# A change to a kernel

A Trainium2 kernel in raw Bass. Each change is traced through the code before it is run; then its result is given, and at the end why.

## The kernel

This version passes the check below.

~~~python
from contextlib import ExitStack
import concourse.bass as bass
from concourse import mybir
F32 = mybir.dt.float32
F32R = mybir.dt.float32r
I32 = mybir.dt.int32
U32 = mybir.dt.uint32
ALU = mybir.AluOpType
ACT = mybir.ActivationFunctionType
P = 128
N_FIELDS = 32
QUAD = P // N_FIELDS
PICKS = 4
FPU = 4
SPG = P // FPU
BLOCK = 64
GROUP = 256
def dlrm_tower(nc, index_t, base_t, pick_ids, pick_tables, dense_t, table, w1_t, b1_t, w2, b2_t, w3_t, out):
    D = table.shape[1]
    ND = dense_t.shape[1]
    H1, H2 = w2.shape
    HALVES = D // P
    UNITS = (N_FIELDS - PICKS) // FPU
    SUBS = BLOCK // SPG
    GATHERS = UNITS * SUBS
    BLOCKS = index_t.shape[1] // GATHERS
    FQ, TQ = BLOCK // QUAD, P // QUAD
    TILES = BLOCKS // 2
    BPG = GROUP // BLOCK
    JOBS = pick_ids.shape[0]
    M1C, M2C = H1 // P, H2 // P
    KC = N_FIELDS // QUAD
    V = pick_tables[0].shape[0]
    VC = 8
    VP = V // VC
    ROWS, COLS = 8, 3
    PIECES = VC * D // 512
    assert HALVES == 2 and ND <= N_FIELDS and VP * VC == V and VP <= P and JOBS == PICKS * BLOCKS // BPG
    with ExitStack() as ctx:
        def sb(name, shape, dt=F32):
            return ctx.enter_context(nc.sbuf_tensor(name, shape, dt))
        def pb(name, shape):
            return ctx.enter_context(nc.psum_tensor(name, shape, F32))
        def sem(name):
            return ctx.enter_context(nc.semaphore(name))
        raw = sb("raw", [P, BLOCKS, GATHERS], U32)
        base = sb("base", [P, GATHERS], U32)
        index = sb("index", [P, BLOCKS, GATHERS], U32)
        rows = [sb(f"rows{r}", [P, SUBS, D]) for r in range(ROWS)]
        cols = [sb(f"cols{r}", [P, HALVES, BLOCK, N_FIELDS]) for r in range(COLS)]
        stage = [sb(f"stage{g}", [P, HALVES, GROUP, PICKS]) for g in range(2)]
        pairs = [sb(f"pairs{p}", [P, KC, P]) for p in range(2)]
        hidden1 = sb("hidden1", [P, M1C, P])
        hidden2 = sb("hidden2", [P, M2C, P])
        score = sb("score", [1, 2, P])
        w1_sb = sb("w1_sb", [P, KC, H1])
        w2_sb = sb("w2_sb", [P, M1C, H2])
        w3_sb = sb("w3_sb", [P, M2C])
        b1_sb = sb("b1_sb", [P, M1C])
        b2_sb = sb("b2_sb", [P, M2C])
        identity = sb("identity", [P, P])
        minus_identity = sb("minus_identity", [P, P], F32R)
        row_number = sb("row_number", [VP, VC])
        pick_id = sb("pick_id", [JOBS, GROUP], I32)
        pick_id_f = sb("pick_id_f", [JOBS, GROUP])
        one_hot = [sb(f"one_hot{k}", [VP, VC, GROUP], F32R) for k in range(2)]
        table_raw = [flat[0:VP, :].rearrange("p (c d) -> p c d", c=VC) for flat in
                     [stage[g][:, :, :, :].rearrange("p h s j -> p (h s j)") for g in range(2)] +
                     [cols[COLS - 1][:, h, :, :].rearrange("p s f -> p (s f)") for h in range(HALVES)]]
        table_hi = sb("table_hi", [VP, PICKS, VC, D], F32R)
        table_lo = sb("table_lo", [VP, PICKS, VC, D], F32R)
        ps_turn = [pb(f"ps_turn{k}", [P, HALVES, BLOCK, FPU]) for k in range(2)]
        ps_gram = [pb(f"ps_gram{k}", [P, FQ, N_FIELDS]) for k in range(2)]
        ps_l1 = pb("ps_l1", [P, M1C, P])
        ps_l23 = pb("ps_l23", [P, 512])
        ps_pick = pb("ps_pick", [P, HALVES, GROUP])
        ps_ids = pb("ps_ids", [P, 512])
        ps_low = [ps_l1[0:VP, :, :].rearrange("p m b -> p (m b)"), ps_l23[0:VP, :]]
        index_loaded = [sem(f"index_loaded{i}") for i in range(2)]
        index_ready = sem("index_ready")
        gathered = [sem(f"gathered{r}") for r in range(ROWS)]
        transposed, cols_ready = sem("transposed"), sem("cols_ready")
        gram_done, pairs_ready = sem("gram_done"), sem("pairs_ready")
        pairs_zeroed = sem("pairs_zeroed")
        dense_loaded = [sem(f"dense_loaded{p}") for p in range(2)]
        identity_zeroed, identity_ready, minus_ready = sem("identity_zeroed"), sem("identity_ready"), sem("minus_ready")
        numbers_ready = sem("numbers_ready")
        w1_loaded, w_loaded = sem("w1_loaded"), sem("w_loaded")
        ids_loaded, ids_ready, ids_spread = sem("ids_loaded"), sem("ids_ready"), sem("ids_spread")
        table_loaded = [sem(f"table_loaded{j}") for j in range(PICKS)]
        hi_ready, low_done, lo_ready = sem("hi_ready"), sem("low_done"), sem("lo_ready")
        one_hot_ready, picked = sem("one_hot_ready"), sem("picked")
        stage_ready, picks_placed = sem("stage_ready"), sem("picks_placed")
        l1_done, hidden1_ready = sem("l1_done"), sem("hidden1_ready")
        l2_done, hidden2_ready = sem("l2_done"), sem("hidden2_ready")
        l3_done, score_ready = sem("l3_done"), sem("score_ready")
        stored = [sem(f"stored{p}") for p in range(2)]
        block = ctx.enter_context(nc.Block())
        @block.sync
        def _(sp):
            sp.dma_start(base[:, :], base_t).then_inc(index_loaded[0], 16)
            index_v = index_t.rearrange("p (t g) -> p t g", t=BLOCKS)
            sp.dma_start(raw[:, 0:1, :], index_v[:, 0:1, :]).then_inc(index_loaded[0], 16)
            sp.dma_start(raw[:, 1:BLOCKS, :], index_v[:, 1:BLOCKS, :]).then_inc(index_loaded[1], 16)
            sp.dma_start(pick_id[:, :], pick_ids).then_inc(ids_loaded, 16)
            def load_table(j):
                sp.dma_start(table_raw[j], pick_tables[j].rearrange("(p c) d -> p c d", c=VC)
                             ).then_inc(table_loaded[j], 16)
            def load_dense(n):
                sp.dma_start(pairs[n % 2][0:ND, 0, :], dense_t[n]).then_inc(dense_loaded[n % 2], 16)
            for j in range(PICKS):
                load_table(j)
            sp.wait_ge(pairs_zeroed, 2)
            load_dense(0)
            load_dense(1)
            sp.dma_start(w1_sb[:, :, :], w1_t).then_inc(w1_loaded, 16)
            sp.dma_start(b1_sb[:, :], b1_t).then_inc(w_loaded, 16)
            sp.dma_start(b2_sb[:, :], b2_t).then_inc(w_loaded, 16)
            sp.dma_start(w3_sb[:, :], w3_t).then_inc(w_loaded, 16)
            sp.dma_start(w2_sb[:, :, :], w2.rearrange("(m p) n -> p m n", p=P)).then_inc(w_loaded, 16)
            for n in range(TILES):
                if n + 2 < TILES:
                    sp.wait_ge(l1_done, n + 1)
                    load_dense(n + 2)
                sp.wait_ge(score_ready, n + 1)
                sp.dma_start(out[n:n + 1, :], score[:, n % 2, :]).then_inc(stored[n % 2], 16)
            for p in range(2):
                sp.wait_ge(stored[p], 16 * (TILES // 2))
        @block.gpsimd
        def _(pool):
            pool.memset(identity[:, :], 0.0).then_inc(identity_zeroed, 1)
            pool.iota(row_number[:, :], [[1, VC]], base=0, channel_multiplier=VC,
                      allow_small_or_imprecise_dtypes=True).then_inc(numbers_ready, 1)
            pool.wait_ge(identity_zeroed, 1)
            pool.affine_select(out=identity[:, :], in_=identity[:, :], compare_op=ALU.not_equal, fill=1.0,
                               base=0, pattern=[[-1, P]], channel_multiplier=1).then_inc(identity_ready, 1)
            pool.wait_ge(index_ready, 1)
            for t in range(BLOCKS):
                if t == 1:
                    pool.wait_ge(index_ready, 2)
                for u in range(UNITS):
                    x = UNITS * t + u
                    if x >= ROWS:
                        pool.wait_ge(transposed, x - ROWS + 1)
                    for k in range(SUBS):
                        pool.indirect_dma_start(
                            out=rows[x % ROWS][:, k, :], out_offset=None, in_=table,
                            in_offset=bass.IndirectOffsetOnAxis(ap=index[:, t, SUBS * u + k:SUBS * u + k + 1], axis=0),
                        ).then_inc(gathered[x % ROWS], 16)
        @block.tensor
        def _(pe):
            def transposes(x):
                pe.wait_ge(gathered[x % ROWS], 16 * SUBS * (x // ROWS + 1))
                if x >= 2:
                    pe.wait_ge(cols_ready, x - 1)
                for h in range(HALVES):
                    for k in range(SUBS):
                        last = pe.transpose(ps_turn[x % 2][:, h, SPG * k:SPG * (k + 1), :],
                                            rows[x % ROWS][:, k, h * P:(h + 1) * P], identity[:, :])
                last.then_inc(transposed, 1)
            def split_table(j):
                pe.wait_ge(hi_ready, j + 1)
                raw_v = table_raw[j].rearrange("p c d -> p (c d)")
                hi_v = table_hi[:, j, :, :].rearrange("p c d -> p (c d)")
                for i in range(PIECES):
                    x = PIECES * j + i
                    if x >= 2:
                        pe.wait_ge(lo_ready, x - 1)
                    pe.matmul(ps_low[x % 2], identity[0:VP, 0:VP], raw_v[:, 512 * i:512 * (i + 1)],
                              start=True, stop=False)
                    pe.matmul(ps_low[x % 2], minus_identity[0:VP, 0:VP], hi_v[:, 512 * i:512 * (i + 1)],
                              start=False, stop=True).then_inc(low_done, 1)
            def spread_ids(q):
                pe.matmul(ps_ids[0:VP, 0:GROUP], identity[0:JOBS, q:q + 1].broadcast_to([JOBS, VP]), pick_id_f[:, :],
                          start=True, stop=True).then_inc(ids_spread, 1)
            def pick(q, h):
                j = q % PICKS
                if h == 0:
                    pe.wait_ge(one_hot_ready, q + 1)
                    if q + 1 < JOBS:
                        spread_ids(q + 1)
                    if q < PICKS:
                        pe.wait_ge(lo_ready, PIECES * (j + 1))
                    if q >= 1:
                        pe.wait_ge(stage_ready, q)
                for c in range(VC):
                    pe.matmul(ps_pick[:, h, :], table_hi[:, j, c, h * P:(h + 1) * P], one_hot[q % 2][:, c, :],
                              start=(c == 0), stop=False)
                    last = pe.matmul(ps_pick[:, h, :], table_lo[:, j, c, h * P:(h + 1) * P], one_hot[q % 2][:, c, :],
                                     start=False, stop=(c == VC - 1))
                if h == HALVES - 1:
                    last.then_inc(picked, 1)
            def gram(b, part):
                if part == 0:
                    pe.wait_ge(cols_ready, UNITS * (b + 1))
                    pe.wait_ge(picks_placed, b + 1)
                    if b >= 2:
                        pe.wait_ge(pairs_ready, b - 1)
                for g in range(FQ // 2 * part, FQ // 2 * (part + 1)):
                    for h in range(HALVES):
                        for j in range(QUAD):
                            x = cols[b % COLS][:, h, QUAD * g + j, :]
                            last = pe.matmul(ps_gram[b % 2][N_FIELDS * j:N_FIELDS * (j + 1), g, :],
                                             x, x, start=(h == 0), stop=(h == HALVES - 1))
                if part == 1:
                    last.then_inc(gram_done, 1)
            def layer1(n):
                pe.wait_ge(pairs_ready, 2 * (n + 1))
                pe.wait_ge(dense_loaded[n % 2], 16 * (n // 2 + 1))
                if n == 0:
                    pe.wait_ge(w1_loaded, 16)
                else:
                    pe.wait_ge(hidden1_ready, n)
                for m in range(M1C):
                    for c in range(KC):
                        last = pe.matmul(ps_l1[:, m, :], w1_sb[:, c, m * P:(m + 1) * P], pairs[n % 2][:, c, :],
                                         start=(c == 0), stop=(c == KC - 1))
                last.then_inc(l1_done, 1)
            def layer2(n):
                pe.wait_ge(hidden1_ready, n + 1)
                if n == 0:
                    pe.wait_ge(w_loaded, 64)
                else:
                    pe.wait_ge(score_ready, n)
                for m in range(M2C):
                    for c in range(M1C):
                        last = pe.matmul(ps_l23[:, m * P:(m + 1) * P], w2_sb[:, c, m * P:(m + 1) * P],
                                         hidden1[:, c, :], start=(c == 0), stop=(c == M1C - 1))
                last.then_inc(l2_done, 1)
            def layer3(n):
                pe.wait_ge(hidden2_ready, n + 1)
                for m in range(M2C):
                    last = pe.matmul(ps_l23[0:1, H2:H2 + P], w3_sb[:, m:m + 1], hidden2[:, m, :],
                                     start=(m == 0), stop=(m == M2C - 1))
                last.then_inc(l3_done, 1)
            pe.wait_ge(identity_ready, 1)
            pe.wait_ge(ids_ready, 1)
            spread_ids(0)
            pe.wait_ge(minus_ready, 1)
            for t in range(BLOCKS):
                for u in range(UNITS):
                    transposes(UNITS * t + u)
                    if t == 0 and u >= UNITS - PICKS:
                        split_table(u - (UNITS - PICKS))
                    if t == 1 and u < PICKS:
                        pick(u, 0)
                        pick(u, 1)
                    if t == 2 and u == 0:
                        gram(0, 0)
                        gram(0, 1)
                    if t >= 2 and u in (1, 2):
                        gram(t - 1, u - 1)
                    if t >= 3 and t % 2 == 1:
                        if u == 1:
                            layer2((t - 3) // 2)
                        if u == 3:
                            layer3((t - 3) // 2)
                    q = PICKS + 2 * ((t - 1) // 2)
                    if 1 <= t and q < JOBS:
                        if t % 2 == 1 and u >= 4:
                            pick(q + (u - 4) // 2, (u - 4) % 2)
                        if t % 2 == 0 and u == 3:
                            pick(q + 1, 1)
                    if t >= 2 and t % 2 == 0 and u == 6:
                        layer1((t - 2) // 2)
            gram(BLOCKS - 1, 0)
            gram(BLOCKS - 1, 1)
            layer1(TILES - 1)
            layer2(TILES - 1)
            layer3(TILES - 1)
        @block.scalar
        def _(act):
            def evacuate(t, u):
                x = UNITS * t + u
                act.wait_ge(transposed, x + 1)
                if u == 0 and t >= COLS:
                    act.wait_ge(gram_done, t - COLS + 1)
                act.copy(cols[t % COLS][:, :, :, FPU * u:FPU * (u + 1)], ps_turn[x % 2][:, :, :, :]
                         ).then_inc(cols_ready, 1)
            def take_pick(q):
                act.wait_ge(picked, q + 1)
                act.copy(stage[q // PICKS % 2][:, :, :, q % PICKS], ps_pick[:, :, :]).then_inc(stage_ready, 1)
            def place(b):
                act.wait_ge(stage_ready, PICKS * (b // BPG + 1))
                if b >= COLS:
                    act.wait_ge(gram_done, b - COLS + 1)
                s = BLOCK * (b % BPG)
                act.copy(cols[b % COLS][:, :, :, N_FIELDS - PICKS:N_FIELDS],
                         stage[b // BPG % 2][:, :, s:s + BLOCK, :]).then_inc(picks_placed, 1)
            def relu1(n):
                act.wait_ge(l1_done, n + 1)
                if n == 0:
                    act.wait_ge(w_loaded, 64)
                else:
                    act.wait_ge(l2_done, n)
                for m in range(M1C):
                    last = act.activation(hidden1[:, m, :], ps_l1[:, m, :], ACT.Relu, bias=b1_sb[:, m:m + 1])
                last.then_inc(hidden1_ready, 1)
            act.wait_ge(identity_ready, 1)
            act.mul(minus_identity[:, :], identity[:, :], -1.0).then_inc(minus_ready, 1)
            for t in range(BLOCKS):
                for u in range(UNITS):
                    if t == 0 and u >= UNITS - PICKS:
                        j = u - (UNITS - PICKS)
                        act.wait_ge(table_loaded[j], 16)
                        act.copy(table_hi[:, j, :, :], table_raw[j]).then_inc(hi_ready, 1)
                    evacuate(t, u)
                    if t == 1 and u < PICKS:
                        take_pick(u)
                    if t == 1 and u == PICKS:
                        place(0)
                    if t >= 2 and u == 0:
                        place(t - 1)
                    q = PICKS + 2 * ((t - 1) // 2)
                    if 1 <= t and q < JOBS:
                        if t % 2 == 1 and u == 5:
                            take_pick(q)
                        if t % 2 == 0 and u == 3:
                            take_pick(q + 1)
                    if t >= 2 and t % 2 == 0 and u == 6:
                        relu1((t - 2) // 2)
            place(BLOCKS - 1)
            relu1(TILES - 1)
        @block.vector
        def _(dve):
            def make_index(t0, t1):
                n = t1 - t0
                dve.tensor_tensor(index[:, t0:t1, :], raw[:, t0:t1, :],
                                  base[:, :].unsqueeze(1).broadcast_to([P, n, GATHERS]), ALU.add).then_inc(index_ready, 1)
            def make_one_hot(q):
                dve.wait_ge(ids_spread, q + 1)
                if q >= 2:
                    dve.wait_ge(picked, q - 1)
                for c in range(VC):
                    last = dve.tensor_scalar(one_hot[q % 2][:, c, :], ps_ids[0:VP, 0:GROUP], row_number[:, c:c + 1],
                                             1.0, ALU.is_equal, ALU.mult)
                last.then_inc(one_hot_ready, 1)
            def regroup(f):
                n, u = f // 2, f % 2
                dve.wait_ge(gram_done, f + 1)
                if n >= 2 and u == 0:
                    dve.wait_ge(l1_done, n - 1)
                for q in range(QUAD):
                    c0 = 1 if q == 0 else 0
                    for j in range(QUAD):
                        last = dve.tensor_copy(
                            pairs[n % 2][N_FIELDS * q:N_FIELDS * (q + 1), c0:KC, TQ * j + FQ * u:TQ * j + FQ * (u + 1)]
                            .rearrange("p c g -> p g c"),
                            ps_gram[f % 2][N_FIELDS * j:N_FIELDS * (j + 1), :, KC * q + c0:KC * (q + 1)])
                last.then_inc(pairs_ready, 1)
            def relu2(n):
                dve.wait_ge(l2_done, n + 1)
                if n == 0:
                    dve.wait_ge(w_loaded, 64)
                for m in range(M2C):
                    last = dve.tensor_scalar(hidden2[:, m, :], ps_l23[:, m * P:(m + 1) * P], b2_sb[:, m:m + 1],
                                             0.0, ALU.add, ALU.max)
                last.then_inc(hidden2_ready, 1)
            def take_score(n):
                dve.wait_ge(l3_done, n + 1)
                if n >= 2:
                    dve.wait_ge(stored[n % 2], 16 * (n // 2))
                dve.tensor_copy(score[:, n % 2, :], ps_l23[0:1, H2:H2 + P]).then_inc(score_ready, 1)
            for p in range(2):
                dve.memset(pairs[p][0:N_FIELDS, 0, :], 0.0).then_inc(pairs_zeroed, 1)
            dve.wait_ge(index_loaded[0], 32)
            make_index(0, 1)
            dve.wait_ge(index_loaded[1], 16)
            make_index(1, BLOCKS)
            dve.wait_ge(ids_loaded, 16)
            dve.tensor_copy(pick_id_f[:, :], pick_id[:, :]).then_inc(ids_ready, 1)
            for x in range(PICKS * PIECES):
                j, i = x // PIECES, x % PIECES
                dve.wait_ge(low_done, x + 1)
                dve.tensor_copy(table_lo[:, j, :, :].rearrange("p c d -> p (c d)")[:, 512 * i:512 * (i + 1)],
                                ps_low[x % 2]).then_inc(lo_ready, 1)
            dve.wait_ge(numbers_ready, 1)
            for q in range(PICKS):
                make_one_hot(q)
            for t in range(1, BLOCKS + 1):
                q = PICKS + 2 * ((t - 1) // 2)
                if t % 2 == 1 and q < JOBS:
                    make_one_hot(q)
                if t % 2 == 1 and t >= 3:
                    relu2((t - 3) // 2)
                if t == 2:
                    regroup(0)
                if t >= 2:
                    regroup(t - 1)
                if t % 2 == 1 and t >= 3:
                    take_score((t - 3) // 2)
                if t % 2 == 1 and q < JOBS:
                    make_one_hot(q + 1)
            relu2(TILES - 1)
            take_score(TILES - 1)
def kernel(**inputs):
    import numpy as np
    import concourse.bacc as bacc
    from concourse.bass_utils import run_bass_kernel_spmd
    nc = bacc.Bacc("TRN2", target_bir_lowering=False, num_devices=1)
    arrays = {}
    def dram(name, a):
        a = np.ascontiguousarray(a)
        arrays[f"in_{name}"] = a
        return nc.dram_tensor(f"in_{name}", a.shape, mybir.dt.from_np(a.dtype), kind="ExternalInput").ap()
    ids = np.asarray(inputs["ids"])
    n_samples = ids.shape[0]
    tiles, blocks, groups = n_samples // P, n_samples // BLOCK, n_samples // GROUP
    tables = [np.asarray(inputs[f"tbl_{f}"]) for f in range(N_FIELDS)]
    smallest = min(t.shape[0] for t in tables)
    picks = [f for f in range(N_FIELDS) if tables[f].shape[0] == smallest][-PICKS:]
    held = [f for f in range(N_FIELDS) if f not in picks]
    order = held + picks
    units = len(held) // FPU
    starts = np.cumsum([0] + [tables[f].shape[0] for f in held])[:-1].astype(np.uint32)
    index_t = ids[:, held].reshape(blocks, BLOCK // SPG, SPG, units, FPU).transpose(2, 4, 0, 3, 1)
    index_t = dram("index_t", index_t.reshape(P, -1).astype(np.uint32))
    base_t = dram("base_t", np.repeat(np.tile(starts.reshape(units, FPU).T, (SPG, 1)), BLOCK // SPG, axis=1))
    table = dram("table", np.concatenate([tables[f] for f in held]))
    pick_ids = dram("pick_ids", ids[:, picks].reshape(groups, GROUP, PICKS).transpose(0, 2, 1)
                    .reshape(groups * PICKS, GROUP).astype(np.int32))
    pick_tables = [dram(f"tbl_{f}", tables[f]) for f in picks]
    dense = np.asarray(inputs["dense_ctx"])
    nd = dense.shape[1]
    dense_t = dram("dense_t", dense.reshape(tiles, P // QUAD, QUAD, nd).transpose(0, 3, 2, 1).reshape(tiles, nd, P))
    w1 = np.asarray(inputs["W_top1"])
    kc = N_FIELDS // QUAD
    w1_t = np.zeros((QUAD, N_FIELDS, kc, w1.shape[1]), w1.dtype)
    for i in range(N_FIELDS):
        for k in range(i + 1, N_FIELDS):
            a, b = min(order[i], order[k]), max(order[i], order[k])
            w1_t[k // kc, i, k % kc] = w1[a * (2 * N_FIELDS - 1 - a) // 2 + b - a - 1]
    w1_t[0, 0:nd, 0] = w1[N_FIELDS * (N_FIELDS - 1) // 2:]
    w1_t = dram("w1_t", w1_t.reshape(P, kc, -1))
    w2 = dram("W_top2", inputs["W_top2"])
    b1_t, b2_t, w3_t = (dram(n, np.asarray(inputs[n]).reshape(-1, P).T) for n in ("b_top1", "b_top2", "W_top3"))
    out = nc.dram_tensor("scores", (tiles, P), F32, kind="ExternalOutput").ap()
    dlrm_tower(nc, index_t, base_t, pick_ids, pick_tables, dense_t, table, w1_t, b1_t, w2, b2_t, w3_t, out)
    result = run_bass_kernel_spmd(nc, [arrays], core_ids=[0])
    scores = np.asarray(result.results[0]["scores"])
    return scores.reshape(tiles, QUAD, P // QUAD).transpose(0, 2, 1).reshape(n_samples, 1)
~~~

## The check

Each version is built for the chip and then run in the instruction-level simulator with its race detector on. The run must end, and the outputs must be finite and agree with the reference within bounds. A version can fail by a data race, a semaphore race, a deadlock, NaN or inf, wrong values, a read of memory that it has not written, or a refusal by the build. The simulator fills memory that was never written with NaN and refuses most reads of bytes that still belong to an earlier tile. The race detector takes semaphore waits and drains, with what follows from them, as order. Queue order serves between TensorE's matmuls and transposes, except in the row-tile case below; on another engine it does not order a compute instruction's write after an earlier compute instruction's read, whatever the distance. It also counts as data races, when nothing orders them, two engines on one PSUM bank and 32-partition quadrant, reads included; two matmuls from different row tiles of one tiling mode into one bank and quadrant; and two Pool instructions in which different Q7 cores both read or both write the same 16 partitions, the cores being counted from each operand's start partition. A wait on an engine's compute instruction covers its earlier compute instructions. Most reads of SBUF or PSUM bytes last written under another tensor's name are refused, padding included.

## Change 1, to the kernel above

~~~diff
--- before.py
+++ after.py
@@ -20,22 +20,29 @@
     ND = dense_t.shape[1]
     H1, H2 = w2.shape
     HALVES = D // P
+    ALL = N_FIELDS // FPU
     UNITS = (N_FIELDS - PICKS) // FPU
     SUBS = BLOCK // SPG
-    GATHERS = UNITS * SUBS
+    GATHERS = ALL * SUBS
     BLOCKS = index_t.shape[1] // GATHERS
     FQ, TQ = BLOCK // QUAD, P // QUAD
     TILES = BLOCKS // 2
     BPG = GROUP // BLOCK
-    JOBS = pick_ids.shape[0]
+    JOBS = PICKS * pick_ids.shape[0]
     M1C, M2C = H1 // P, H2 // P
     KC = N_FIELDS // QUAD
     V = pick_tables[0].shape[0]
     VC = 8
     VP = V // VC
-    ROWS, COLS = 8, 3
+    ROWS, COLS, TURNS = 8, 3, 3
     PIECES = VC * D // 512
-    assert HALVES == 2 and ND <= N_FIELDS and VP * VC == V and VP <= P and JOBS == PICKS * BLOCKS // BPG
+    assert HALVES == 2 and ND <= N_FIELDS and VP * VC == V and VP <= P and BPG == PICKS == 4
+    def units(t):
+        return ALL if t < BPG else UNITS
+    def unit(t, u):
+        return ALL * min(t, BPG) + UNITS * max(t - BPG, 0) + u
+    def gram_parts(t):
+        return {2: (0, 4), 3: (4, 8), 4: (8, 12), 5: (12, 16)} if t % 2 == 1 else {1: (0, 6), 2: (6, 11), 3: (11, 16)}
     with ExitStack() as ctx:
         def sb(name, shape, dt=F32):
             return ctx.enter_context(nc.sbuf_tensor(name, shape, dt))
@@ -61,21 +68,19 @@
         identity = sb("identity", [P, P])
         minus_identity = sb("minus_identity", [P, P], F32R)
         row_number = sb("row_number", [VP, VC])
-        pick_id = sb("pick_id", [JOBS, GROUP], I32)
-        pick_id_f = sb("pick_id_f", [JOBS, GROUP])
+        pick_id = [sb(f"pick_id{k}", [VP, 2, GROUP], I32) for k in range(2)]
         one_hot = [sb(f"one_hot{k}", [VP, VC, GROUP], F32R) for k in range(2)]
         table_raw = [flat[0:VP, :].rearrange("p (c d) -> p c d", c=VC) for flat in
-                     [stage[g][:, :, :, :].rearrange("p h s j -> p (h s j)") for g in range(2)] +
-                     [cols[COLS - 1][:, h, :, :].rearrange("p s f -> p (s f)") for h in range(HALVES)]]
+                     [cols[COLS - 1][:, h, :, :].rearrange("p s f -> p (s f)") for h in range(HALVES)] +
+                     [stage[1][:, :, :, :].rearrange("p h s j -> p (h s j)")] * 2]
         table_hi = sb("table_hi", [VP, PICKS, VC, D], F32R)
         table_lo = sb("table_lo", [VP, PICKS, VC, D], F32R)
-        ps_turn = [pb(f"ps_turn{k}", [P, HALVES, BLOCK, FPU]) for k in range(2)]
+        ps_turn = [pb(f"ps_turn{k}", [P, HALVES, BLOCK, FPU]) for k in range(TURNS)]
         ps_gram = [pb(f"ps_gram{k}", [P, FQ, N_FIELDS]) for k in range(2)]
         ps_l1 = pb("ps_l1", [P, M1C, P])
-        ps_l23 = pb("ps_l23", [P, 512])
         ps_pick = pb("ps_pick", [P, HALVES, GROUP])
-        ps_ids = pb("ps_ids", [P, 512])
-        ps_low = [ps_l1[0:VP, :, :].rearrange("p m b -> p (m b)"), ps_l23[0:VP, :]]
+        ps_ids = pb("ps_ids", [P, GROUP])
+        ps_low = [ps_l1[0:VP, :, :].rearrange("p m b -> p (m b)"), ps_pick[0:VP, :, :].rearrange("p h s -> p (h s)")]
         index_loaded = [sem(f"index_loaded{i}") for i in range(2)]
         index_ready = sem("index_ready")
         gathered = [sem(f"gathered{r}") for r in range(ROWS)]
@@ -86,11 +91,12 @@
         identity_zeroed, identity_ready, minus_ready = sem("identity_zeroed"), sem("identity_ready"), sem("minus_ready")
         numbers_ready = sem("numbers_ready")
         w1_loaded, w_loaded = sem("w1_loaded"), sem("w_loaded")
-        ids_loaded, ids_ready, ids_spread = sem("ids_loaded"), sem("ids_ready"), sem("ids_spread")
+        ids_loaded, ids_spread = [sem(f"ids_loaded{k}") for k in range(2)], sem("ids_spread")
         table_loaded = [sem(f"table_loaded{j}") for j in range(PICKS)]
         hi_ready, low_done, lo_ready = sem("hi_ready"), sem("low_done"), sem("lo_ready")
         one_hot_ready, picked = sem("one_hot_ready"), sem("picked")
         stage_ready, picks_placed = sem("stage_ready"), sem("picks_placed")
+        last_pairs_ready = sem("last_pairs_ready")
         l1_done, hidden1_ready = sem("l1_done"), sem("hidden1_ready")
         l2_done, hidden2_ready = sem("l2_done"), sem("hidden2_ready")
         l3_done, score_ready = sem("l3_done"), sem("score_ready")
@@ -102,23 +108,36 @@
             index_v = index_t.rearrange("p (t g) -> p t g", t=BLOCKS)
             sp.dma_start(raw[:, 0:1, :], index_v[:, 0:1, :]).then_inc(index_loaded[0], 16)
             sp.dma_start(raw[:, 1:BLOCKS, :], index_v[:, 1:BLOCKS, :]).then_inc(index_loaded[1], 16)
-            sp.dma_start(pick_id[:, :], pick_ids).then_inc(ids_loaded, 16)
+            def load_ids(m):
+                g, j = m // 2, 2 * (m % 2)
+                sp.dma_start(pick_id[m % 2][:, :, :], pick_ids[g, j:j + 2, :].unsqueeze(0).broadcast_to([VP, 2, GROUP])
+                             ).then_inc(ids_loaded[m % 2], 16)
             def load_table(j):
                 sp.dma_start(table_raw[j], pick_tables[j].rearrange("(p c) d -> p c d", c=VC)
                              ).then_inc(table_loaded[j], 16)
             def load_dense(n):
                 sp.dma_start(pairs[n % 2][0:ND, 0, :], dense_t[n]).then_inc(dense_loaded[n % 2], 16)
-            for j in range(PICKS):
-                load_table(j)
+            load_table(0)
+            load_table(1)
+            load_ids(0)
+            load_ids(1)
             sp.wait_ge(pairs_zeroed, 2)
             load_dense(0)
             load_dense(1)
+            sp.wait_ge(table_loaded[0], 16)
+            load_table(2)
+            sp.wait_ge(table_loaded[1], 16)
             sp.dma_start(w1_sb[:, :, :], w1_t).then_inc(w1_loaded, 16)
             sp.dma_start(b1_sb[:, :], b1_t).then_inc(w_loaded, 16)
             sp.dma_start(b2_sb[:, :], b2_t).then_inc(w_loaded, 16)
             sp.dma_start(w3_sb[:, :], w3_t).then_inc(w_loaded, 16)
             sp.dma_start(w2_sb[:, :, :], w2.rearrange("(m p) n -> p m n", p=P)).then_inc(w_loaded, 16)
+            sp.wait_ge(low_done, 3 * PIECES)
+            load_table(3)
             for n in range(TILES):
+                if n + 2 < JOBS // 2:
+                    sp.wait_ge(ids_spread, 2 * (n + 1))
+                    load_ids(n + 2)
                 if n + 2 < TILES:
                     sp.wait_ge(l1_done, n + 1)
                     load_dense(n + 2)
@@ -138,8 +157,8 @@
             for t in range(BLOCKS):
                 if t == 1:
                     pool.wait_ge(index_ready, 2)
-                for u in range(UNITS):
-                    x = UNITS * t + u
+                for u in range(units(t)):
+                    x = unit(t, u)
                     if x >= ROWS:
                         pool.wait_ge(transposed, x - ROWS + 1)
                     for k in range(SUBS):
@@ -151,15 +170,18 @@
         def _(pe):
             def transposes(x):
                 pe.wait_ge(gathered[x % ROWS], 16 * SUBS * (x // ROWS + 1))
-                if x >= 2:
-                    pe.wait_ge(cols_ready, x - 1)
+                if x >= TURNS:
+                    pe.wait_ge(cols_ready, x - TURNS + 1)
                 for h in range(HALVES):
                     for k in range(SUBS):
-                        last = pe.transpose(ps_turn[x % 2][:, h, SPG * k:SPG * (k + 1), :],
+                        last = pe.transpose(ps_turn[x % TURNS][:, h, SPG * k:SPG * (k + 1), :],
                                             rows[x % ROWS][:, k, h * P:(h + 1) * P], identity[:, :])
                 last.then_inc(transposed, 1)
             def split_table(j):
                 pe.wait_ge(hi_ready, j + 1)
+                if j == 3:
+                    pe.wait_ge(hidden1_ready, 1)
+                    pe.wait_ge(stage_ready, 2)
                 raw_v = table_raw[j].rearrange("p c d -> p (c d)")
                 hi_v = table_hi[:, j, :, :].rearrange("p c d -> p (c d)")
                 for i in range(PIECES):
@@ -170,17 +192,12 @@
                               start=True, stop=False)
                     pe.matmul(ps_low[x % 2], minus_identity[0:VP, 0:VP], hi_v[:, 512 * i:512 * (i + 1)],
                               start=False, stop=True).then_inc(low_done, 1)
-            def spread_ids(q):
-                pe.matmul(ps_ids[0:VP, 0:GROUP], identity[0:JOBS, q:q + 1].broadcast_to([JOBS, VP]), pick_id_f[:, :],
-                          start=True, stop=True).then_inc(ids_spread, 1)
             def pick(q, h):
                 j = q % PICKS
                 if h == 0:
                     pe.wait_ge(one_hot_ready, q + 1)
-                    if q + 1 < JOBS:
-                        spread_ids(q + 1)
                     if q < PICKS:
-                        pe.wait_ge(lo_ready, PIECES * (j + 1))
+                        pe.wait_ge(lo_ready, PIECES * (3 if j < 2 else 4))
                     if q >= 1:
                         pe.wait_ge(stage_ready, q)
                 for c in range(VC):
@@ -190,27 +207,30 @@
                                      start=False, stop=(c == VC - 1))
                 if h == HALVES - 1:
                     last.then_inc(picked, 1)
-            def gram(b, part):
-                if part == 0:
-                    pe.wait_ge(cols_ready, UNITS * (b + 1))
-                    pe.wait_ge(picks_placed, b + 1)
+            def gram(b, g0, g1):
+                if g0 == 0:
+                    pe.wait_ge(cols_ready, unit(b + 1, 0))
+                    if b >= BPG:
+                        pe.wait_ge(picks_placed, b - BPG + 1)
                     if b >= 2:
                         pe.wait_ge(pairs_ready, b - 1)
-                for g in range(FQ // 2 * part, FQ // 2 * (part + 1)):
+                for g in range(g0, g1):
                     for h in range(HALVES):
                         for j in range(QUAD):
                             x = cols[b % COLS][:, h, QUAD * g + j, :]
                             last = pe.matmul(ps_gram[b % 2][N_FIELDS * j:N_FIELDS * (j + 1), g, :],
                                              x, x, start=(h == 0), stop=(h == HALVES - 1))
-                if part == 1:
+                if g1 == FQ:
                     last.then_inc(gram_done, 1)
             def layer1(n):
                 pe.wait_ge(pairs_ready, 2 * (n + 1))
+                if n == TILES - 1:
+                    pe.wait_ge(last_pairs_ready, 1)
                 pe.wait_ge(dense_loaded[n % 2], 16 * (n // 2 + 1))
                 if n == 0:
                     pe.wait_ge(w1_loaded, 16)
                 else:
-                    pe.wait_ge(hidden1_ready, n)
+                    pe.wait_ge(score_ready, n)
                 for m in range(M1C):
                     for c in range(KC):
                         last = pe.matmul(ps_l1[:, m, :], w1_sb[:, c, m * P:(m + 1) * P], pairs[n % 2][:, c, :],
@@ -220,73 +240,75 @@
                 pe.wait_ge(hidden1_ready, n + 1)
                 if n == 0:
                     pe.wait_ge(w_loaded, 64)
-                else:
-                    pe.wait_ge(score_ready, n)
+                    pe.wait_ge(lo_ready, PIECES * PICKS)
                 for m in range(M2C):
                     for c in range(M1C):
-                        last = pe.matmul(ps_l23[:, m * P:(m + 1) * P], w2_sb[:, c, m * P:(m + 1) * P],
+                        last = pe.matmul(ps_l1[:, m, :], w2_sb[:, c, m * P:(m + 1) * P],
                                          hidden1[:, c, :], start=(c == 0), stop=(c == M1C - 1))
                 last.then_inc(l2_done, 1)
             def layer3(n):
                 pe.wait_ge(hidden2_ready, n + 1)
                 for m in range(M2C):
-                    last = pe.matmul(ps_l23[0:1, H2:H2 + P], w3_sb[:, m:m + 1], hidden2[:, m, :],
+                    last = pe.matmul(ps_l1[0:1, M2C, :], w3_sb[:, m:m + 1], hidden2[:, m, :],
                                      start=(m == 0), stop=(m == M2C - 1))
                 last.then_inc(l3_done, 1)
             pe.wait_ge(identity_ready, 1)
-            pe.wait_ge(ids_ready, 1)
-            spread_ids(0)
             pe.wait_ge(minus_ready, 1)
             for t in range(BLOCKS):
-                for u in range(UNITS):
-                    transposes(UNITS * t + u)
-                    if t == 0 and u >= UNITS - PICKS:
-                        split_table(u - (UNITS - PICKS))
-                    if t == 1 and u < PICKS:
-                        pick(u, 0)
-                        pick(u, 1)
-                    if t == 2 and u == 0:
-                        gram(0, 0)
-                        gram(0, 1)
-                    if t >= 2 and u in (1, 2):
-                        gram(t - 1, u - 1)
-                    if t >= 3 and t % 2 == 1:
-                        if u == 1:
-                            layer2((t - 3) // 2)
-                        if u == 3:
-                            layer3((t - 3) // 2)
-                    q = PICKS + 2 * ((t - 1) // 2)
-                    if 1 <= t and q < JOBS:
-                        if t % 2 == 1 and u >= 4:
-                            pick(q + (u - 4) // 2, (u - 4) % 2)
-                        if t % 2 == 0 and u == 3:
-                            pick(q + 1, 1)
-                    if t >= 2 and t % 2 == 0 and u == 6:
-                        layer1((t - 2) // 2)
-            gram(BLOCKS - 1, 0)
-            gram(BLOCKS - 1, 1)
+                for u in range(units(t)):
+                    transposes(unit(t, u))
+                    if t == 1 and u in (4, 5, 6):
+                        split_table(u - 4)
+                    if t == 3 and u == 6:
+                        split_table(3)
+                    if 2 <= t and t % 2 == 0 and t - 2 < JOBS and u in (3, 4):
+                        pick(t - 2, u - 3)
+                    if 2 <= t and t % 2 == 0 and t - 2 < JOBS and u == 6:
+                        pick(t - 1, 0)
+                    if 3 <= t and t % 2 == 1 and t - 3 < JOBS and u == 0:
+                        pick(t - 2, 1)
+                    if t >= 3 and t % 2 == 1 and u == 1:
+                        layer1((t - 3) // 2)
+                    if t >= 1 and u in gram_parts(t):
+                        gram(t - 1, *gram_parts(t)[u])
+                    if t >= 4 and t % 2 == 0 and u == 0:
+                        layer2((t - 4) // 2)
+                    if t >= 4 and t % 2 == 0 and u == 4:
+                        layer3((t - 4) // 2)
+            layer2(TILES - 2)
+            gram(BLOCKS - 1, 0, FQ)
+            layer3(TILES - 2)
             layer1(TILES - 1)
             layer2(TILES - 1)
             layer3(TILES - 1)
         @block.scalar
         def _(act):
             def evacuate(t, u):
-                x = UNITS * t + u
+                x = unit(t, u)
                 act.wait_ge(transposed, x + 1)
                 if u == 0 and t >= COLS:
                     act.wait_ge(gram_done, t - COLS + 1)
-                act.copy(cols[t % COLS][:, :, :, FPU * u:FPU * (u + 1)], ps_turn[x % 2][:, :, :, :]
+                act.copy(cols[t % COLS][:, :, :, FPU * u:FPU * (u + 1)], ps_turn[x % TURNS][:, :, :, :]
                          ).then_inc(cols_ready, 1)
+            def make_hi(j):
+                act.wait_ge(table_loaded[j], 16)
+                act.copy(table_hi[:, j, :, :], table_raw[j]).then_inc(hi_ready, 1)
+            def spread_ids(q):
+                m = q // 2
+                act.wait_ge(ids_loaded[m % 2], 16 * (m // 2 + 1))
+                if q >= 1:
+                    act.wait_ge(one_hot_ready, q)
+                act.copy(ps_ids[0:VP, :], pick_id[m % 2][:, q % 2, :]).then_inc(ids_spread, 1)
             def take_pick(q):
                 act.wait_ge(picked, q + 1)
                 act.copy(stage[q // PICKS % 2][:, :, :, q % PICKS], ps_pick[:, :, :]).then_inc(stage_ready, 1)
             def place(b):
-                act.wait_ge(stage_ready, PICKS * (b // BPG + 1))
+                act.wait_ge(stage_ready, PICKS * (b // BPG))
                 if b >= COLS:
                     act.wait_ge(gram_done, b - COLS + 1)
                 s = BLOCK * (b % BPG)
                 act.copy(cols[b % COLS][:, :, :, N_FIELDS - PICKS:N_FIELDS],
-                         stage[b // BPG % 2][:, :, s:s + BLOCK, :]).then_inc(picks_placed, 1)
+                         stage[(b // BPG - 1) % 2][:, :, s:s + BLOCK, :]).then_inc(picks_placed, 1)
             def relu1(n):
                 act.wait_ge(l1_done, n + 1)
                 if n == 0:
@@ -298,29 +320,38 @@
                 last.then_inc(hidden1_ready, 1)
             act.wait_ge(identity_ready, 1)
             act.mul(minus_identity[:, :], identity[:, :], -1.0).then_inc(minus_ready, 1)
+            spread_ids(0)
             for t in range(BLOCKS):
-                for u in range(UNITS):
-                    if t == 0 and u >= UNITS - PICKS:
-                        j = u - (UNITS - PICKS)
-                        act.wait_ge(table_loaded[j], 16)
-                        act.copy(table_hi[:, j, :, :], table_raw[j]).then_inc(hi_ready, 1)
+                for u in range(units(t)):
+                    if t == 1 and u in (4, 5, 6):
+                        make_hi(u - 4)
+                    if t == 3 and u == 6:
+                        make_hi(3)
                     evacuate(t, u)
-                    if t == 1 and u < PICKS:
-                        take_pick(u)
-                    if t == 1 and u == PICKS:
-                        place(0)
-                    if t >= 2 and u == 0:
+                    if t >= 2 and t % 2 == 0 and t - 2 < JOBS and u == 4:
+                        take_pick(t - 2)
+                    if t >= 3 and t % 2 == 1 and t - 3 < JOBS and u == 0:
+                        take_pick(t - 2)
+                    if t > BPG and (t - 1) % BPG == 0 and u == 0:
                         place(t - 1)
-                    q = PICKS + 2 * ((t - 1) // 2)
-                    if 1 <= t and q < JOBS:
-                        if t % 2 == 1 and u == 5:
-                            take_pick(q)
-                        if t % 2 == 0 and u == 3:
-                            take_pick(q + 1)
-                    if t >= 2 and t % 2 == 0 and u == 6:
-                        relu1((t - 2) // 2)
-            place(BLOCKS - 1)
-            relu1(TILES - 1)
+                    if t > BPG and t % BPG != 0 and u == 5:
+                        place(t)
+                    if t >= 2 and t % 2 == 0 and t < JOBS and u == 3:
+                        spread_ids(t)
+                    if t % 2 == 1 and t < JOBS and u == 2:
+                        spread_ids(t)
+                    if t >= 3 and t % 2 == 1 and u == 3:
+                        relu1((t - 3) // 2)
+            last = TILES - 1
+            act.wait_ge(gram_done, BLOCKS)
+            for q in range(QUAD // 2, QUAD):
+                for j in range(QUAD):
+                    moved = act.copy(
+                        pairs[last % 2][N_FIELDS * q:N_FIELDS * (q + 1), :, TQ * j + FQ:TQ * j + 2 * FQ]
+                        .rearrange("p c g -> p g c"),
+                        ps_gram[(BLOCKS - 1) % 2][N_FIELDS * j:N_FIELDS * (j + 1), :, KC * q:KC * (q + 1)])
+            moved.then_inc(last_pairs_ready, 1)
+            relu1(last)
         @block.vector
         def _(dve):
             def make_index(t0, t1):
@@ -331,16 +362,15 @@
                 dve.wait_ge(ids_spread, q + 1)
                 if q >= 2:
                     dve.wait_ge(picked, q - 1)
-                for c in range(VC):
-                    last = dve.tensor_scalar(one_hot[q % 2][:, c, :], ps_ids[0:VP, 0:GROUP], row_number[:, c:c + 1],
-                                             1.0, ALU.is_equal, ALU.mult)
-                last.then_inc(one_hot_ready, 1)
+                dve.tensor_tensor(one_hot[q % 2][:, :, :], ps_ids[0:VP, :].unsqueeze(1).broadcast_to([VP, VC, GROUP]),
+                                  row_number[:, :].unsqueeze(2).broadcast_to([VP, VC, GROUP]), ALU.is_equal
+                                  ).then_inc(one_hot_ready, 1)
             def regroup(f):
                 n, u = f // 2, f % 2
                 dve.wait_ge(gram_done, f + 1)
                 if n >= 2 and u == 0:
                     dve.wait_ge(l1_done, n - 1)
-                for q in range(QUAD):
+                for q in range(QUAD // 2 if f == BLOCKS - 1 else QUAD):
                     c0 = 1 if q == 0 else 0
                     for j in range(QUAD):
                         last = dve.tensor_copy(
@@ -353,44 +383,44 @@
                 if n == 0:
                     dve.wait_ge(w_loaded, 64)
                 for m in range(M2C):
-                    last = dve.tensor_scalar(hidden2[:, m, :], ps_l23[:, m * P:(m + 1) * P], b2_sb[:, m:m + 1],
+                    last = dve.tensor_scalar(hidden2[:, m, :], ps_l1[:, m, :], b2_sb[:, m:m + 1],
                                              0.0, ALU.add, ALU.max)
                 last.then_inc(hidden2_ready, 1)
             def take_score(n):
                 dve.wait_ge(l3_done, n + 1)
                 if n >= 2:
                     dve.wait_ge(stored[n % 2], 16 * (n // 2))
-                dve.tensor_copy(score[:, n % 2, :], ps_l23[0:1, H2:H2 + P]).then_inc(score_ready, 1)
+                dve.tensor_copy(score[:, n % 2, :], ps_l1[0:1, M2C, :]).then_inc(score_ready, 1)
             for p in range(2):
                 dve.memset(pairs[p][0:N_FIELDS, 0, :], 0.0).then_inc(pairs_zeroed, 1)
             dve.wait_ge(index_loaded[0], 32)
             make_index(0, 1)
             dve.wait_ge(index_loaded[1], 16)
             make_index(1, BLOCKS)
-            dve.wait_ge(ids_loaded, 16)
-            dve.tensor_copy(pick_id_f[:, :], pick_id[:, :]).then_inc(ids_ready, 1)
-            for x in range(PICKS * PIECES):
-                j, i = x // PIECES, x % PIECES
-                dve.wait_ge(low_done, x + 1)
-                dve.tensor_copy(table_lo[:, j, :, :].rearrange("p c d -> p (c d)")[:, 512 * i:512 * (i + 1)],
-                                ps_low[x % 2]).then_inc(lo_ready, 1)
             dve.wait_ge(numbers_ready, 1)
-            for q in range(PICKS):
-                make_one_hot(q)
+            def take_lo(j):
+                for i in range(PIECES):
+                    x = PIECES * j + i
+                    dve.wait_ge(low_done, x + 1)
+                    dve.tensor_copy(table_lo[:, j, :, :].rearrange("p c d -> p (c d)")[:, 512 * i:512 * (i + 1)],
+                                    ps_low[x % 2]).then_inc(lo_ready, 1)
+            make_one_hot(0)
             for t in range(1, BLOCKS + 1):
-                q = PICKS + 2 * ((t - 1) // 2)
-                if t % 2 == 1 and q < JOBS:
-                    make_one_hot(q)
-                if t % 2 == 1 and t >= 3:
-                    relu2((t - 3) // 2)
-                if t == 2:
-                    regroup(0)
-                if t >= 2:
-                    regroup(t - 1)
-                if t % 2 == 1 and t >= 3:
-                    take_score((t - 3) // 2)
-                if t % 2 == 1 and q < JOBS:
-                    make_one_hot(q + 1)
+                if t == 1:
+                    take_lo(0)
+                    take_lo(1)
+                    take_lo(2)
+                if t % 2 == 1 and t < JOBS:
+                    make_one_hot(t)
+                if t == 3:
+                    take_lo(3)
+                if t % 2 == 0 and t >= 4:
+                    relu2((t - 4) // 2)
+                regroup(t - 1)
+                if t % 2 == 0 and t >= 4:
+                    take_score((t - 4) // 2)
+                if t % 2 == 0 and t < JOBS:
+                    make_one_hot(t)
             relu2(TILES - 1)
             take_score(TILES - 1)
 def kernel(**inputs):
@@ -409,16 +439,14 @@
     tables = [np.asarray(inputs[f"tbl_{f}"]) for f in range(N_FIELDS)]
     smallest = min(t.shape[0] for t in tables)
     picks = [f for f in range(N_FIELDS) if tables[f].shape[0] == smallest][-PICKS:]
-    held = [f for f in range(N_FIELDS) if f not in picks]
-    order = held + picks
-    units = len(held) // FPU
-    starts = np.cumsum([0] + [tables[f].shape[0] for f in held])[:-1].astype(np.uint32)
-    index_t = ids[:, held].reshape(blocks, BLOCK // SPG, SPG, units, FPU).transpose(2, 4, 0, 3, 1)
+    order = [f for f in range(N_FIELDS) if f not in picks] + picks
+    units = N_FIELDS // FPU
+    starts = np.cumsum([0] + [tables[f].shape[0] for f in order])[:-1].astype(np.uint32)
+    index_t = ids[:, order].reshape(blocks, BLOCK // SPG, SPG, units, FPU).transpose(2, 4, 0, 3, 1)
     index_t = dram("index_t", index_t.reshape(P, -1).astype(np.uint32))
     base_t = dram("base_t", np.repeat(np.tile(starts.reshape(units, FPU).T, (SPG, 1)), BLOCK // SPG, axis=1))
-    table = dram("table", np.concatenate([tables[f] for f in held]))
-    pick_ids = dram("pick_ids", ids[:, picks].reshape(groups, GROUP, PICKS).transpose(0, 2, 1)
-                    .reshape(groups * PICKS, GROUP).astype(np.int32))
+    table = dram("table", np.concatenate([tables[f] for f in order]))
+    pick_ids = dram("pick_ids", ids[:, picks].reshape(groups, GROUP, PICKS).transpose(0, 2, 1)[1:].astype(np.int32))
     pick_tables = [dram(f"tbl_{f}", tables[f]) for f in picks]
     dense = np.asarray(inputs["dense_ctx"])
     nd = dense.shape[1]
~~~

### Trace

1. Hunks, in order.
- Constants: `ALL`=8, `GATHERS`=16, `TURNS`=3, `JOBS`=4·(groups−1)=BLOCKS−4; `units`, `unit`, `gram_parts` added.
- Buffers: `pick_id` becomes two int32 [VP,2,256]; `table_raw` is `cols[2]` halves, then `stage[1]` twice; three `ps_turn`; `ps_l23` removed; `ps_low` is `ps_l1`, `ps_pick`.
- Semaphores: two `ids_loaded`, `last_pairs_ready`; `ids_ready` removed.
- SP: broadcast `load_ids`; table 3 loaded late.
- Pool: 8 units for t<4.
- PE: waits changed in `transposes`, `split_table`, `pick`, `gram`, `layer1`, `layer2`; layers 2 and 3 write `ps_l1`; new schedule.
- ACT: `make_hi`, `spread_ids`, `place` shifted one group, tail copies from `ps_gram`.
- DVE: one `tensor_tensor` per one-hot, `take_lo`, half-length last `regroup`.
- Host: all 32 tables concatenated; `pick_ids[1:]`.

2. Space. PSUM: `ps_turn` 3×2048 B, `ps_gram` 2×2048 B, `ps_l1` 2048 B (`ps_low` takes 512 columns, so M1C=4), `ps_pick` 2048 B, `ps_ids` 1024 B: eight banks. In SBUF the id buffers grow from 2 KiB to 4 KiB and `raw`, `index` by one seventh. BLOCKS is not printed, so the total cannot be formed.

3. Operands. `spread_ids` is a ScalarE copy from int32 SBUF into fp32 PSUM, a 4-byte write. The one-hot `tensor_tensor` has one PSUM input, `ps_ids`, and one SBUF input, both from partition 0. `load_ids` repeats its source only, and int32 goes to int32 with no cast. The old layout needed H2+128≤512, so M2C≤3 and `ps_l1[0:1, M2C, :]` is in range. The table sizes are not printed, so the size of the index sums is left open.

4. Turn ring. Can transposes overwrite an unevacuated bank? x=3 writes `ps_turn[0]` after `cols_ready`≥1, the copy of x=0. x=32 is `unit(4,0)`; it writes slot 2 after `cols_ready`≥30, the copy of x=29. `gram(3,0,..)` waits for `unit(4,0)`=32 and `gram(4,..)` for 39. The counts agree on Pool, PE and ACT.

5. Table aliases. Does `evacuate(2,0)` overwrite `cols[2]` under the split? It waits for `transposed`≥17, which PE increments after `split_table(0..2)` at t=1, and a wait covers earlier PE work. Table 3 lands in `stage[1]` after `sp.wait_ge(low_done, 3 * PIECES)`=12; PE had waited `hi_ready`≥3, so ACT's read of table 2 is covered too. `take_pick(4)` first rewrites `stage[1]` at t=6, behind `picked`≥5, later on PE than `split_table(3)`.

6. `ps_low` sharing. `pick(0,0)` at t=2,u=3 waits for `lo_ready`≥12, so DVE has left both banks; `layer1(0)` at t=3,u=1 follows it. `split_table(3)` at t=3,u=6 waits `hidden1_ready`≥1 (`relu1(0)` at t=3,u=3 has read `ps_l1`) and `stage_ready`≥2 (`take_pick(1)` at t=3,u=0 has read `ps_pick`). `layer2(0)` and `pick(2,0)` both wait `lo_ready`≥16. Closed.

7. `ps_l1` chain. `layer1(n)` → `l1_done` → `relu1(n)` → `hidden1_ready` → `layer2(n)` → `l2_done` → `relu2(n)` → `hidden2_ready` → `layer3(n)` → `l3_done` → `take_score(n)` → `score_ready` → `layer1(n+1)`. The removed wait `hidden1_ready, n` is implied by `score_ready, n`. Every user of the bank sits on this one chain.

8. Ids and one-hots. `spread_ids(q)` waits `one_hot_ready`≥q before rewriting `ps_ids`; `make_one_hot(q)` waits `ids_spread`≥q+1 and `picked`≥q−1. `load_ids(2)` rewrites `pick_id[0]` after `ids_spread`≥2; `spread_ids(4)` waits `ids_loaded[0]`≥32, and only one DMA per semaphore is in flight. The last load is m=JOBS/2−1, since n+2<JOBS//2, and the last spread is q=JOBS−1.

9. Is there a wait cycle? DVE t=1: `take_lo(0..2)` (PE t=1,u=4..6), `make_one_hot(1)` (ACT t=1,u=2), `regroup(0)` (`gram_done` 1 at u=5). t=2: `regroup(1)` (PE u=3), `make_one_hot(2)` (`picked` 1 at u=4, spread at u=3). t=3: `make_one_hot(3)`, `take_lo(3)`, `regroup(2)`; PE before u=6 needs only `pairs_ready`≥2. Middle trip t=10: DVE runs `relu2(3)` (PE u=0), `regroup(9)` (u=3), `take_score(3)` (u=4), `make_one_hot(10)` (`picked` 9, u=4). SP issues `load_ids(n+2)` after score n−1, at t=2n+2; ACT needs it at t=2n+4. Each wait points backwards.

10. Placement. `place(4)` runs at t=5,u=0 after `take_pick(3)`, waits `stage_ready`≥4 and reads `stage[0]`, which holds group 1, the first row of `pick_ids[1:]`. `place(5..7)` run at u=5, `place(8)` at t=9,u=0 after `take_pick(7)`. `gram(b)` waits `picks_placed`≥b−3, the count of `place(b)`. `take_pick(8)` rewrites `stage[0]` at t=10 behind `picked`≥9; PE waited `picks_placed`≥4 in `gram(7)` before that, so `place(7)`'s read is covered. BLOCKS−1 is 3 mod 4 and is placed at u=5.

11. The tail. BLOCKS is even, so the last gram writes `ps_gram[1]`, one bank, and raises `gram_done` to BLOCKS. ACT runs `act.wait_ge(gram_done, BLOCKS)` and reads `ps_gram[(BLOCKS - 1) % 2][N_FIELDS * j:N_FIELDS * (j + 1), :, KC * q:KC * (q + 1)]` for q=2,3 and j=0..3. DVE's `regroup(BLOCKS-1)` runs `dve.wait_ge(gram_done, f + 1)` and reads `ps_gram[f % 2]` for q=0,1 and j=0..3. Columns are 16..31 against 1..15, but j=0..3 covers partitions 0–31, 32–63, 64–95, 96–127 on both engines.

12. Does any wait order those two sets of reads? ACT's last waits before its copies are `transposed`, `l1_done`≥TILES−1, `l2_done`≥TILES−2, `stage_ready` and `gram_done`≥BLOCKS. The last gram waited `pairs_ready`≥BLOCKS−2 only, that is `regroup(BLOCKS-3)`. DVE before its copies waits `l2_done`≥TILES−1 and `gram_done`; these carry ACT's work up to the last `evacuate`, not the tail copies. `last_pairs_ready` and `pairs_ready`≥BLOCKS are waited on by PE alone, in `layer1(TILES-1)`, after both sets. The Trainium skill, "PSUM — Partial Sum Buffer", states that a ScalarE read and a VectorE read on one bank and quadrant collide even on disjoint columns, and the check counts this as a data race. The two engines are unordered on four quadrants of `ps_gram[1]`.

13. Remaining tail accesses. The writes into `pairs[last % 2]` are disjoint: DVE fills partitions 0–63, ACT 64–127. ACT's overwrite follows `layer1(TILES-3)`'s read through `l1_done`≥TILES−1 in `relu1(TILES-2)`. PE's `layer3(TILES-2)` gets `hidden2_ready` from `relu2` at t=BLOCKS, which precedes `regroup`; the run can end.

14. Weighing. Steps 4–10 close on printed waits, and the operands of step 3 are legal as printed. The SBUF total is unformed and remains only a possible refusal. The conflict of steps 11–12 lacks an order on every schedule, and nothing certain comes before it. The forecast is a data race: ScalarE and VectorE reading `ps_gram[1]` in the same bank and quadrants after the last gram.

Verdict before the run: it fails with a data race (chance of passing: 5 in 100).

### Result

The version failed with a data race.

~~~text
PsumBankConflict: PSUM bank conflict (core 0): Activation READ(ps_gram1) and the earlier DVE READ(ps_gram1) both use PSUM bank 4, partitions 0-31, and nothing orders them: the earlier instruction is DVE instruction #593 and engine Activation is only synchronized with DVE instructions through #570.
Prior Instruction I-10653 : DVE TensorCopy out=[dt.float32@pairs1_set+32784:[[1024, 32], [1, 16], [128, 8]]] in=[dt.float32@ps_gram1_set+8:[[512, 32], [32, 16], [1, 8]]] 
Current Instruction I-9884 : ACT TensorCopy wait:S[gram_done]>=32 out=[dt.float32@pairs1_set+65552:[[1024, 32], [1, 16], [128, 8]]] in=[dt.float32@ps_gram1_set+16:[[512, 32], [32, 16], [1, 8]]] 
~~~

## Trying a fix

Steps 11 and 12 found this fault. In the message, Activation's read at `ps_gram1_set+16` is the tail copy for `q`=2, `j`=0 behind `gram_done>=32`. DVE #593 at offset 8 is `regroup(31)` with `q`=1, `j`=0. Synchronization stops at #570. A repair must keep the engines on different quadrants: each takes two values of `j`, then they swap behind waits.

~~~diff
--- before.py
+++ after.py
@@ -97,5 +97,5 @@
         one_hot_ready, picked = sem("one_hot_ready"), sem("picked")
         stage_ready, picks_placed = sem("stage_ready"), sem("picks_placed")
-        last_pairs_ready = sem("last_pairs_ready")
+        last_pairs_ready, last_half_ready = sem("last_pairs_ready"), sem("last_half_ready")
         l1_done, hidden1_ready = sem("l1_done"), sem("hidden1_ready")
         l2_done, hidden2_ready = sem("l2_done"), sem("hidden2_ready")
@@ -226,5 +226,5 @@
                 pe.wait_ge(pairs_ready, 2 * (n + 1))
                 if n == TILES - 1:
-                    pe.wait_ge(last_pairs_ready, 1)
+                    pe.wait_ge(last_pairs_ready, 2)
                 pe.wait_ge(dense_loaded[n % 2], 16 * (n // 2 + 1))
                 if n == 0:
@@ -345,11 +345,14 @@
             last = TILES - 1
             act.wait_ge(gram_done, BLOCKS)
-            for q in range(QUAD // 2, QUAD):
-                for j in range(QUAD):
-                    moved = act.copy(
-                        pairs[last % 2][N_FIELDS * q:N_FIELDS * (q + 1), :, TQ * j + FQ:TQ * j + 2 * FQ]
-                        .rearrange("p c g -> p g c"),
-                        ps_gram[(BLOCKS - 1) % 2][N_FIELDS * j:N_FIELDS * (j + 1), :, KC * q:KC * (q + 1)])
-            moved.then_inc(last_pairs_ready, 1)
+            for j0 in (QUAD // 2, 0):
+                if j0 == 0:
+                    act.wait_ge(last_half_ready, 1)
+                for q in range(QUAD // 2, QUAD):
+                    for j in range(j0, j0 + QUAD // 2):
+                        moved = act.copy(
+                            pairs[last % 2][N_FIELDS * q:N_FIELDS * (q + 1), :, TQ * j + FQ:TQ * j + 2 * FQ]
+                            .rearrange("p c g -> p g c"),
+                            ps_gram[(BLOCKS - 1) % 2][N_FIELDS * j:N_FIELDS * (j + 1), :, KC * q:KC * (q + 1)])
+                moved.then_inc(last_pairs_ready, 1)
             relu1(last)
         @block.vector
@@ -371,11 +374,16 @@
                 if n >= 2 and u == 0:
                     dve.wait_ge(l1_done, n - 1)
-                for q in range(QUAD // 2 if f == BLOCKS - 1 else QUAD):
-                    c0 = 1 if q == 0 else 0
-                    for j in range(QUAD):
-                        last = dve.tensor_copy(
-                            pairs[n % 2][N_FIELDS * q:N_FIELDS * (q + 1), c0:KC, TQ * j + FQ * u:TQ * j + FQ * (u + 1)]
-                            .rearrange("p c g -> p g c"),
-                            ps_gram[f % 2][N_FIELDS * j:N_FIELDS * (j + 1), :, KC * q + c0:KC * (q + 1)])
+                tail = f == BLOCKS - 1
+                for j0 in (0, QUAD // 2):
+                    if tail and j0 > 0:
+                        last.then_inc(last_half_ready, 1)
+                        dve.wait_ge(last_pairs_ready, 1)
+                    for q in range(QUAD // 2 if tail else QUAD):
+                        c0 = 1 if q == 0 else 0
+                        for j in range(j0, j0 + QUAD // 2):
+                            last = dve.tensor_copy(
+                                pairs[n % 2][N_FIELDS * q:N_FIELDS * (q + 1), c0:KC, TQ * j + FQ * u:TQ * j + FQ * (u + 1)]
+                                .rearrange("p c g -> p g c"),
+                                ps_gram[f % 2][N_FIELDS * j:N_FIELDS * (j + 1), :, KC * q + c0:KC * (q + 1)])
                 last.then_inc(pairs_ready, 1)
             def relu2(n):
~~~

DVE starts on partitions 0-63 and ACT on 64-127; each signals its first half before it waits for the other, so the swap cannot deadlock. The writes into `pairs` stay on disjoint partitions. `layer1(TILES - 1)` now waits for count 2, which covers both ACT halves. One more semaphore is used and no memory. A value error or a later tail fault could still have been hidden, but the chains of steps 7 and 13 hold. Chance of passing: 88 in 100.

The patched version passed the check.

The run confirms that no unordered pair is left in `ps_gram[1]` and that the outputs agree; the patched version was not run on a chip. The patch cures the fault and keeps the split by `q`. It gives up free running at the swap, where each engine waits for the other's first half. "A repair must keep the engines on different quadrants" is too strong: ordering all the reads would do too.

## Why change 1 failed

The deciding rule comes from the Trainium skill, "PSUM — Partial Sum Buffer": two engines on one bank and 32-partition quadrant collide, read against read and disjoint columns included, while different quadrants of one bank run clean. Before the change DVE alone read `ps_gram`. A chip would be harmed too wherever the reads overlap, as both start on the same count: that page reports status 1004 and wrong data for colliding readers.

The trace in hindsight. The forecast was right, and steps 11 and 12 decided it. The SBUF total left open in steps 2 and 14 is settled, since the kernel built. The index sums left open in step 3 rested on unprinted table sizes; the patched version keeps those lines and agrees with the reference in the simulator. The waits closed in steps 4–10 stand unchanged in that version. Step 7's "Every user of the bank sits on this one chain" is too wide: `split_table` and `take_lo` also use `ps_l1`, through `ps_low[0]`, and the waits of step 6 order them against the chain. Of the tail's waits in step 12, the one on `last_pairs_ready` in `layer1(TILES-1)` now asks for 2. The trace named no second fault, and the run showed none.

To carry over. When the evacuation of one PSUM bank is shared between ScalarE and VectorE, check that at any time the two are on different 32-partition quadrants, or that waits order them. Disjoint columns within the same bank and quadrant still collide, even when both engines only read.
